# A change to a kernel

A Trainium2 kernel in raw Bass. Each change is traced through the code before it is run; then its result is given, and at the end why.

## The inputs

From the reference program:

~~~python
kernel_name = 'mk_adj_preln_d4_adj_256_8db07b'
~~~

The reference program's inputs, by name, type and shape:

~~~text
x: float32 [128, 64, 256]
adj: float32 [64, 64]
L0_gnn_Wg0: float32 [256, 256]
L0_gnn_bg0: float32 [256]
L0_gnn_Wg1: float32 [256, 256]
L0_gnn_bg1: float32 [256]
L0_gnn_Wih: float32 [4, 1024, 256]
L0_gnn_Whh: float32 [4, 1024, 256]
L0_gnn_bih: float32 [4, 1024]
L0_gnn_bhh: float32 [4, 1024]
L1_gnn_W_lin: float32 [256, 256]
L1_gnn_W_val: float32 [256, 256]
L1_gnn_a: float32 [4, 64]
L1_gnn_W_out: float32 [256, 256]
L1_gnn_src: int32 [512]
L1_gnn_dst: int32 [512]
L2_gnn_W1: float32 [512, 256]
L2_gnn_b1: float32 [512]
L2_gnn_g1: float32 [512]
L2_gnn_be1: float32 [512]
L2_gnn_W2: float32 [256, 512]
L2_gnn_b2: float32 [256]
L2_gnn_g2: float32 [256]
L2_gnn_be2: float32 [256]
L3_gnn_W: float32 [256, 256]
L3_gnn_a: float32 [512, 1]
~~~

## The kernel

This version passes the check below. Parts that the changes do not touch are left out, as marked.

~~~python
from contextlib import ExitStack
import concourse.bass as bass
from concourse import mybir
F32 = mybir.dt.float32
F32R = mybir.dt.float32r
I32 = mybir.dt.int32
ALU = mybir.AluOpType
ACT = mybir.ActivationFunctionType
AX = mybir.AxisListType
P = 128
BATCH, NODES, D = 128, 64, 256
ROWS = BATCH * NODES
KD = D // P
TILE_GRAPHS = P // NODES
GT = 4
GROWS = GT * P
NG = ROWS // GROWS
# ... lines 18 to 23 left out
KH = HID2 // P
# ... lines 25 to 30 left out
NX = 4
# ... lines 32 to 77 left out
class Late:
    ROWS_AT, CONSTS_AT, RANK_AT = 212864, 212352, 208256
    def __init__(self, core, a):
# ... lines 81 to 107 left out
        self.stored = []
class Tables:
    BYTES = 22016
    def __init__(self, core, at, late):
# ... lines 112 to 157 left out
        for g in range(TILE_GRAPHS):
            r = slice(g * NODES, (g + 1) * NODES)
# ... lines 160 to 166 left out
    def __init__(self, eng, sem, n=0):
        self.eng, self.sem, self.n = eng, sem, n
# ... lines 169 to 172 left out
def gcn_phase(core, x, w, bg, adj_t, HT, wih, lstm_first):
    nc = core.nc
    NB = 4
    NI = NG // NB
    STAGES = 4
    with ExitStack() as ctx:
# ... lines 179 to 183 left out
        HI0, LO0, HI1 = (slice(i * P // 4, i * P // 4 + 1) for i in range(3))
# ... lines 185 to 209 left out
        out_done = core.sem("a_out")
# ... lines 211 to 221 left out
        with nc.Block() as block:
            @block.sync
            def _(sp):
                sp.dma_start(xt[0], x[0]).then_inc(x_in[0], 16)
                sp.wait_ge(zeroed, 1)
                for g in range(TILE_GRAPHS):
                    r = slice(g * NODES, (g + 1) * NODES)
# ... lines 229 to 255 left out
            def _(dve):
# ... lines 257 to 263 left out
                def moment(it, b):
# ... lines 265 to 271 left out
                    V.tensor_tensor(ve[b][:, :], ve[b][:, :], mv[b][:, :, 1], ALU.add).then_inc(var_eps, 1)
                def normalise(it, b):
                    dve.wait_ge(rstd_ready, n(it, b))
                    for j in range(GT):
                        last = V.tensor_scalar(xt[b][:, j, :], xt[b][:, j, :], mv[b][:, j, 0:1],
                                               rstd[b][:, j:j + 1], ALU.subtract, ALU.mult)
# ... lines 278 to 285 left out
                def row_sums():
                    lo_rows = slice(P // 4, P // 2)
# ... lines 288 to 312 left out
                def body(it):
                    more = not (isinstance(it, int) and it == NI - 1)
                    for s in range(1, STAGES - 1):
                        for b in range(NB):
# ... lines 317 to 322 left out
                            if not more and s == 2:
                                cols = slice(b * D, (b + 1) * D)
# ... lines 325 to 330 left out
            def _(act):
# ... lines 332 to 335 left out
                def body(it):
# ... lines 337 to 349 left out
                    for b in range(NB):
                        act.wait_ge(mm_done, mm(it, STAGES - 1, b))
                        nc.scalar.activation(HTg[:, :, NB * it + b, :], pV[b], ACT.Relu).then_inc(out_done, 1)
# ... lines 353 to 356 left out
            def _(pe):
# ... lines 358 to 365 left out
                def neighbours(it, s, b, rows):
                    pe.wait_ge(hi_done, half(it, s, b))
                    for k in range(KD):
                        c = slice(k * P, (k + 1) * P)
# ... lines 370 to 373 left out
                def body(it):
                    for b in range(NB):
                        wait(pe, out_done, n(it, b) - NB)
# ... lines 377 to 381 left out
                    for b in range(NB):
                        halves_ready(it, 1, b)
                        for f in range(KD):
                            c = slice(f * P, (f + 1) * P)
# ... lines 386 to 390 left out
                    for b in range(NB):
                        halves_ready(it, 2, b)
                        for j in range(GT):
                            c = slice(j * P, (j + 1) * P)
# ... lines 395 to 405 left out
def lstm_phase(core, wih, whh, bih, bhh, HT, first, spill, spilled, x, tables, late):
    nc = core.nc
    NC4 = 4 * D
    I, F, G, O = range(4)
    SIG = {I: ACT.Sigmoid, F: ACT.Sigmoid, G: ACT.Tanh, O: ACT.Sigmoid}
    with ExitStack() as ctx:
# ... lines 412 to 480 left out
        with nc.Block() as block:
            @block.sync
            def _(sp):
# ... lines 484 to 497 left out
                for i in range(SPILLS):
                    if i == 2:
                        sp.wait_ge(gate_mm, end.gate(1, end.p - 1, 0, 1) + 4)
                        sp.wait_ge(spilled[0], 16)
                        for b in range(2):
                            part = slice(b * GROWS, (b + 1) * GROWS)
# ... lines 504 to 506 left out
                    part = slice(i * rows, (i + 1) * rows)
                    sp.dma_start(spill[:, :, part], HT[:, :, part]).then_inc(spilled[min(i, 1)], 16)
            @block.tensor
            def _(pe):
                for plan in plans:
                    slot = plan.p % 2
                    wait(pe, w_ready, w_count[plan.p - 1])
                    def body(it, plan=plan, slot=slot):
                        for t in range(plan.p):
                            for b in range(2):
                                for s in range(2):
# ... lines 518 to 527 left out
                                    for g in plan.order(t):
                                        c = slice(g * D + s * P, g * D + s * P + P)
# ... lines 530 to 561 left out
            def _(pool):
                for plan in plans[1:]:
                    def body(it, plan=plan):
                        for t in range(1, plan.p):
                            for b in range(2):
                                for s in range(2):
                                    pool.wait_ge(gate_act, plan.gate(it, t, b, s) + 2)
                                    nc.gpsimd.tensor_tensor(gate[s][:, I, 0:plan.n], gate[s][:, I, 0:plan.n],
                                                            gate[s][:, G, 0:plan.n], ALU.mult).then_inc(ig_ready, 1)
# ... lines 571 to 580 left out
            def _(dve):
                dve.wait_ge(bias_in, 32)
                nc.vector.tensor_tensor(bias[:, :, :], bias[:, :, :], bias2[:, :, :], ALU.add).then_inc(bias_ready, 1)
# ... lines 584 to 602 left out
                def sort_keys():
# ... lines 604 to 607 left out
                    V.scalar_tensor_tensor(out=tables.key_row[:, :], in0=tables.src_row[:, :], scalar=float(EDGES),
                                           in1=tables.iota_row[:, :], op0=ALU.mult, op1=ALU.add)
                    link(V.scalar_tensor_tensor(out=tables.key_col[:, :], in0=tables.src_col[:, :], scalar=float(EDGES),
                                                in1=tables.iota_col[:, :], op0=ALU.mult, op1=ALU.add))
# ... lines 612 to 614 left out
                def count_less(first, end):
                    link(V.tensor_reduce(tables.rank[:, first:end], tables.less[:, first:end, :], AX.X, ALU.add))
# ... lines 617 to 620 left out
                def spread_ends():
# ... lines 622 to 625 left out
                    V.tensor_reduce(tab["strip"][:, :], tab["ident"][:, :].rearrange("p (s c) -> p c s", c=SLOTS)[:, 0:HEADS, :],
                                    AX.X, ALU.add)
                    link(V.memset(tab["sign"][:, :, :], 0.0))
                def degrees():
                    link(V.tensor_tensor(tables.eye2[:, :], tab["ident"][:, 0:NODES], tab["ident"][:, NODES:], ALU.add))
                    V.tensor_tensor(tables.an_t2[:, :], tables.an_t2[:, :], tables.eye2[:, :], ALU.add)
                    link(V.tensor_tensor(tables.an[:, :], tables.adj2[:, :], tables.eye2[:, :], ALU.add))
                    link(V.tensor_tensor(tables.diag[:, :], tables.an[:, :], tables.eye2[:, :], ALU.mult))
                    link(V.tensor_tensor(tables.an[:, :], tables.an[:, :], tables.an_t2[:, :], ALU.add))
                    link(V.tensor_tensor(tables.an[:, :], tables.an[:, :], tables.diag[:, :], ALU.subtract))
                    V.tensor_reduce(tables.deg[:, :], tables.an[:, :], AX.X, ALU.add).then_inc(tables.deg_ready, 1)
                def fold():
                    link(V.scalar_tensor_tensor(out=tables.a_abs[:, :], in0=tables.a_row[:, :], scalar=-1.0, in1=tables.a_row[:, :],
                                                op0=ALU.mult, op1=ALU.max))
                    for k in range(KD):
                        V.scalar_tensor_tensor(out=tables.wq[:, k, :], in0=tables.w_raw[:, 0, k, :], scalar=1.0 - LEAK,
                                               in1=tables.a_abs[:, :], op0=ALU.mult, op1=ALU.mult)
                        last = V.scalar_tensor_tensor(out=tables.prod[:, k, :], in0=tables.w_raw[:, 0, k, :], scalar=LEAK,
                                                      in1=tables.a_row[:, :], op0=ALU.mult, op1=ALU.mult)
                    link(last)
                def signs():
                    V.tensor_reduce(tab["wl"][:, :, 0:HEADS], tables.prod[:, :, :].rearrange("p k (h d) -> p k h d", h=HEADS), AX.X, ALU.add)
# ... lines 648 to 650 left out
                    for k in range(KD):
                        for h in range(2):
                            r, col = slice(h * DH, (h + 1) * DH), SLOTS - 2 + h
# ... lines 654 to 658 left out
                def scale_columns():
                    dve.wait_ge(tables.root_ready, 2)
                    link(V.tensor_scalar(tables.scaled[:, :], tables.eye2[:, :], tables.dcol[:, 0:1], None, ALU.mult))
# ... lines 662 to 690 left out
                for plan in plans:
                    n, T = plan.n, plan.p
                    after = plans[plan.p] if plan.p < SKIPS else None
                    def body(it, end=False, plan=plan, after=after, n=n, T=T):
                        for t in range(T):
                            for b in range(2):
                                for s in range(2):
# ... lines 698 to 710 left out
                                    if t == 0:
                                        dve.wait_ge(gate_act, g0 + 2)
                                        nc.vector.tensor_tensor(c, gate[s][:, I, 0:n], gate[s][:, G, 0:n],
                                                                ALU.mult).then_inc(cell_ready, 1)
                                    else:
                                        dve.wait_ge(gate_act, g0 + 3)
                                        nc.vector.tensor_tensor(c, gate[s][:, F, 0:n], c, ALU.mult).then_inc(fc_ready, 1)
                                        dve.wait_ge(fc_ready, plan.later(it, t, b, s) + 1)
                                        dve.wait_ge(ig_ready, plan.later(it, t, b, s) + 1)
                                        nc.vector.tensor_tensor(c, c, gate[s][:, I, 0:n], ALU.add).then_inc(cell_ready, 1)
                                    dve.wait_ge(gate_act, g0 + ng)
                                    dve.wait_ge(tanh_ready, un + 1)
                                    if t == T - 1:
                                        nc.vector.tensor_tensor(plan.windows(it, b, s, t), plan.flat(gate[s][:, O, :]),
                                                                plan.flat(tc[s][:, :]), ALU.mult).then_inc(h_ready, 1)
                                    else:
                                        nc.vector.tensor_tensor(tc[s][:, 0:n], gate[s][:, O, 0:n], tc[s][:, 0:n],
                                                                ALU.mult).then_inc(h_ready, 1)
# ... lines 729 to 756 left out
def edge_attention(core, x, x2, tables, h_rows, spilled, pairs, late):
# ... lines 758 to 760 left out
    NJ = QT // GT
# ... lines 762 to 765 left out
    with ExitStack() as ctx:
# ... lines 767 to 795 left out
        pTr = pT[:, :, :].rearrange("p k (a d) -> p (k a) d", d=D)
# ... lines 797 to 800 left out
        names = ("half_set t1 x1_done stats var_eps rstd_ready normed t2 h_hi h_lo u_mm s_hi  s_lo "
                 "lin_mm lin_row lin_t lin_done z_mm r_done e_mm soft exp_done at_mm "
                 "at_hi at_lo pairs_made full_mm inverse full_done dst_mm dst_done yT_mm y_hi y_lo o_mm x2_done moved").split()
        sem = {n: core.sem("c_" + n) for n in names}
# ... lines 805 to 811 left out
        total, inv = work[:, 2, 0:NODES], work[:, 2, NODES:2 * NODES]
        halves = (slice(0, NODES), slice(NODES, P))
# ... lines 814 to 817 left out
        with nc.Block() as block:
            @block.sync
            def _(sp):
# ... lines 821 to 835 left out
                def body(q, last=False):
# ... lines 837 to 845 left out
                    if last:
                        sp.wait_ge(sem["t2"], NG)
                        for b in range(2):
                            sp.wait_ge(x1_out[b], 16 * NG // 2)
# ... lines 850 to 872 left out
                for b in range(NR):
                    late.stored.append((x1_moved[b], 32 * NQ * NH // NR))
            @block.gpsimd
            def _(pool):
# ... lines 877 to 879 left out
                def normalise(q, m):
# ... lines 881 to 889 left out
                    nc.gpsimd.tensor_tensor(xn[:, NT:, :], xn[:, NT:, :], rstd[:, NT:].unsqueeze(2).to_broadcast(shape),
                                            ALU.mult).then_inc(sem["normed"], 1)
                def make_pairs(first, end):
                    for n in range(first, end):
                        c, half = n // 2, slice(n % 2 * NODES // 2, (n % 2 + 1) * NODES // 2)
                        shape = [P, NODES // 2, NODES]
                        nc.gpsimd.tensor_tensor(pairs[:, c, :].rearrange("p (i j) -> p i j", j=NODES)[:, half, :],
                                                tab["src"][:, c, half].unsqueeze(2).to_broadcast(shape),
                                                tab["dst"][:, c, :].unsqueeze(1).to_broadcast(shape),
                                                ALU.mult).then_inc(sem["pairs_made"], 1)
# ... lines 900 to 916 left out
            def _(pe):
                def turn_back(q, m):
# ... lines 919 to 922 left out
                    for t in range(GT):
                        for k in range(KD):
                            last = nc.tensor.transpose(pTr[:, t, k * P:(k + 1) * P],
# ... lines 926 to 935 left out
                def linear(q, m):
                    G = NJ * q + m
                    pe.wait_ge(sem["h_hi"], G + 1)
                    pe.wait_ge(sem["h_lo"], G + 1)
# ... lines 940 to 950 left out
                def project(q, m, t):
# ... lines 952 to 954 left out
                    c = slice(t * P, (t + 1) * P)
# ... lines 956 to 964 left out
                        nc.tensor.matmul(pZ[i % 2][:, k, :], keys[:, i, k * P:(k + 1) * P], tab["both"][:, :],
                                         start=True, stop=True).then_inc(sem["z_mm"], 1)
# ... lines 967 to 982 left out
                    nc.tensor.matmul(pE, lin[:, 0:P], f32(tab["both"][:, :]), start=False, stop=True).then_inc(sem["e_mm"], 1)
# ... lines 984 to 988 left out
                def fill(q, n):
# ... lines 990 to 995 left out
                    cols = slice(n * EDGES, (n + 1) * EDGES)
# ... lines 997 to 1027 left out
                def project_out(q, h):
# ... lines 1029 to 1033 left out
                    for t in range(GT // 2):
                        for k in range(KD):
                            c = slice((GT // 2 * k + t) * P, (GT // 2 * k + t + 1) * P)
                            last = mm3(nc, pO[b][:, t * D:(t + 1) * D], yT_hi[b][:, c], yT_lo[b][:, c],
                                       tab["wo_hi"][:, k, :], tab["wo_lo"][:, k, :], k == 0, k == KD - 1)
                    last.then_inc(sem["o_mm"], 1)
# ... lines 1040 to 1142 left out
            def _(act):
# ... lines 1144 to 1189 left out
                def body(q, last=False):
# ... lines 1191 to 1199 left out
                    for h in range(NH):
                        act.wait_ge(sem["yT_mm"], NH * q + h + 1)
                        if h >= 2:
                            act.wait_ge(sem["o_mm"], NH * q + h - 1)
# ... lines 1204 to 1223 left out
            def _(dve):
                V = nc.vector
                def add_x(q, m):
                    G = NJ * q + m
                    dve.wait_ge(sem["t1"], G + 1)
                    V.tensor_tensor(xt[m % 2][:, :, :], pTr, xt[m % 2][:, :, :], ALU.add).then_inc(sem["x1_done"], 1)
# ... lines 1230 to 1237 left out
                def moments(q, m):
# ... lines 1239 to 1246 left out
                    V.tensor_tensor(ve[:, :], ve[:, :], mv[:, :, 1], ALU.add).then_inc(sem["var_eps"], 1)
                def normalise(q, m):
# ... lines 1249 to 1251 left out
                    for t in range(NT):
                        last = V.tensor_scalar(xn[:, t, :], xt[m % 2][:, t, :], mv[:, t, 0:1],
                                               rstd[:, t:t + 1], ALU.subtract, ALU.mult)
                    last.then_inc(sem["normed"], 1)
                def lo_halves(q, m):
                    dve.wait_ge(sem["h_hi"], NJ * q + m + 1)
                    V.scalar_tensor_tensor(out=hT_lo[m % 2][:, :, :], in0=pT[:, :, :], scalar=0.0,
                                           in1=f32(hT_hi[m % 2][:, :, :]), op0=ALU.max, op1=ALU.subtract).then_inc(sem["h_lo"], 1)
                def split_lin(q, m):
# ... lines 1261 to 1268 left out
                    tiles = slice(GT * (m % NJ), GT * (m % NJ) + GT)
                    for i, r in enumerate(halves):
                        last = V.tensor_copy(rows[r, i, :, tiles, :], part[r])
# ... lines 1272 to 1283 left out
                def softmax_step(q, n):
                    w = [work[:, i, :] for i in range(4)]
                    cut = tab["cut"]
                    if n == 0:
                        dve.wait_ge(sem["e_mm"], q + 1)
                        ins = V.tensor_tensor(w[0], pE, tab["log_w"][:, :], ALU.add)
                    if n == 1:
                        ins = V.tensor_tensor_scan(w[1], cut[:, 0:EDGES], w[0], 0.0, ALU.add, ALU.max)
                    if n == 2:
                        ins = V.tensor_tensor_scan(w[2][:, ::-1], cut[:, EDGES:0:-1], w[1][:, ::-1], 0.0, ALU.add, ALU.max)
# ... lines 1294 to 1301 left out
                def share(q, n):
                    rows, nodes = pD[n % (2 * KD)].rearrange("p (i j) -> p i j", j=NODES), slice(n * IF, (n + 1) * IF)
                    at = SOFT * q + 4 + 2 * n
                    dve.wait_ge(sem["full_mm"], NF * q + n + 1)
                    V.tensor_reduce(total[:, nodes], rows, AX.X, ALU.add).then_inc(sem["soft"], 1)
# ... lines 1307 to 1309 left out
                    V.reciprocal(inv[:, nodes], total[:, nodes]).then_inc(sem["inverse"], 1)
                    dve.wait_ge(sem["inverse"], NF * q + n + 1)
                    V.tensor_tensor(full[:, n * EDGES:(n + 1) * EDGES].rearrange("p (i j) -> p i j", j=NODES), rows,
                                    inv[:, nodes].unsqueeze(2).to_broadcast([P, IF, NODES]), ALU.mult).then_inc(sem["full_done"], 1)
# ... lines 1314 to 1347 left out
                def body(q, last=False):
# ... lines 1349 to 1360 left out
                    def add_out(h):
                        dve.wait_ge(sem["o_mm"], NH * q + h + 1)
                        dve.wait_ge(x1_moved[h % NR], 32 * ((NH // NR) * q + h // NR) + 16)
                        part = x1[h % NR][:, :, :].rearrange("p a d -> p (a d)")
                        V.tensor_tensor(part, pO[h % 2], part, ALU.add).then_inc(sem["x2_done"], 1)
                    lo_of_sums(0)
                    for h in range(NH):
                        if h + 1 < NH:
                            lo_of_sums(h + 1)
                        add_out(h)
# ... lines 1371 to 1375 left out
                def edge_rows():
                    V.tensor_tensor(tab["both"][:, :], oh_s, oh_d, ALU.add)
                    dve.wait_ge(tables.products, CHOSEN)
                    V.tensor_tensor(picked, pZ[0][0:NODES, 0, :], oh_d[0:NODES, :], ALU.mult).then_inc(tables.made, 1)
                    V.scalar_tensor_tensor(out=late.hat[:, :], in0=tables.an_t2[:, :], scalar=tables.dcol[:, 0:1],
                                           in1=pE[:, 0:NODES], op0=ALU.mult, op1=ALU.mult).then_inc(tables.made, 1)
# ... lines 1382 to 1384 left out
                    link(V.tensor_scalar(tab["cut"][:, :], tab["cut"][:, :], 1.0, BIG, ALU.subtract, ALU.mult))
                def edge_weight():
                    dve.wait_ge(tables.products, WEIGHED)
                    V.tensor_scalar(weight, pZ[0][:, 1, :], LOG_EPS, None, ALU.add).then_inc(tables.made, 1)
# ... lines 1389 to 1423 left out
def conv_first(core, x2, H1, st1, W2, mhalf, late):
    nc = core.nc
    NI = NG // 2
    with ExitStack() as ctx:
# ... lines 1428 to 1439 left out
        pW = ps("d_pW", [P, KH, GROWS])
        names = ("half_set step w1_ready hat_ready stats var_eps rstd_ready normed "
                 "h_done agg_mm g_hi_done g_lo_done w1_mm h1_done").split()
        sem = {n: core.sem("d_" + n) for n in names}
        H1g = H1.rearrange("p k (g c) -> p k g c", c=GROWS)
        with nc.Block() as block:
            @block.sync
            def _(sp):
                for stored, count in late.stored:
                    sp.wait_ge(stored, count)
# ... lines 1450 to 1455 left out
            def _(pool):
# ... lines 1457 to 1461 left out
                with pool.Fori(0, NG) as g:
                    root(g)
            @block.tensor
            def _(pe):
# ... lines 1466 to 1474 left out
                def aggregate(g, b):
                    pe.wait_ge(sem["h_done"], g + 1)
                    for k in range(KD):
                        c = slice(k * P, (k + 1) * P)
# ... lines 1479 to 1482 left out
                def first(g, b):
                    pe.wait_ge(sem["g_hi_done"], g + 1)
                    pe.wait_ge(sem["g_lo_done"], g + 1)
                    for m in range(KH):
                        wait(pe, sem["h1_done"], KH * (g - 1) + m + 1)
                        c = slice(m * P, (m + 1) * P)
                        for k in range(KD):
                            last = mm3(nc, pW[:, m, :], w1_hi[:, k, c], w1_lo[:, k, c], g_hi[b][:, k, :], g_lo[b][:, k, :],
# ... lines 1491 to 1493 left out
                first(NG - 1, 1)
            @block.scalar
            def _(act):
                act.wait_ge(late.cols_in, 16 * len(late.cols))
                def keep(g, first, end):
                    for m in range(first, end):
                        act.wait_ge(sem["w1_mm"], KH * g + m + 1)
                        nc.scalar.activation(H1g[:, m, g, :], pW[:, m, :], ACT.Identity, bias=b1[:, m:m + 1])\
# ... lines 1502 to 1507 left out
                def body(it):
                    for b in range(2):
# ... lines 1510 to 1514 left out
                        if not (isinstance(g, int) and g == NG - 1):
# ... lines 1516 to 1519 left out
                keep(NG - 1, 0, KH)
            @block.vector
            def _(dve):
                V = nc.vector
                link = Chain(dve, sem["step"])
                def moments(g, b):
# ... lines 1526 to 1536 left out
                    V.tensor_tensor(ve[:, :], ve[:, :], mv[:, :, 1], ALU.add).then_inc(sem["var_eps"], 1)
                def normalise(g, b):
# ... lines 1539 to 1541 left out
                    for t in range(GT):
                        last = V.tensor_scalar(xn[b][:, t, :], xt[b][:, t, :], mv[:, t, 0:1], rstd[:, t:t + 1],
                                               ALU.subtract, ALU.mult)
# ... lines 1545 to 1555 left out
                for g in range(TILE_GRAPHS):
                    r = slice(g * NODES, (g + 1) * NODES)
# ... lines 1558 to 1563 left out
                def body(it):
                    for b in range(2):
                        g = 2 * it + b
                        if not (isinstance(g, int) and g == NG - 1):
# ... lines 1568 to 1574 left out
                        if not (isinstance(g, int) and g >= NG - 2):
                            moments(g + 2, b)
                        if isinstance(g, int) and g == NG - 2:
                            split_w2()
                both_ends(dve, NI, body)
                for g in (NG - 2, NG - 1):
                    for m in range(KH):
                        measure(g, m)
def row_buffers(H1):
    free = H1[:, KD:, :].rearrange("p k (g t d) -> p (k g) t d", t=GT, d=D)
    return ([free[:, at + b] for b in range(n)] for at, n in ((0, NX), (NX, 2), (NX + 2, 2)))
def conv_second(core, a, x2, H1, st1, st2, W2, mhalf, late):
    nc = core.nc
    NI = NG // 2
    with ExitStack() as ctx:
# ... lines 1590 to 1598 left out
        names = "consts cleared folds halves first_relu first_lo step affine_ready relu_done hi_done lo_done o_mm o_done".split()
        sem = {n: core.sem("f_" + n) for n in names}
# ... lines 1601 to 1607 left out
        with nc.Block() as block:
            @block.sync
            def _(sp):
                for t, src in loads:
                    sp.dma_start(t, src).then_inc(sem["consts"], 16)
                sp.wait_ge(sem["relu_done"], NG)
# ... lines 1614 to 1616 left out
            def _(pool):
# ... lines 1618 to 1626 left out
                for i in range(2):
                    wait(pool, sem["folds"], i)
                    nc.gpsimd.tensor_tensor(late.prod[:, :, :], late.w_raw[:, :, :],
                                            late.a_row[:, i, :].unsqueeze(1).to_broadcast([P, KD, D]), ALU.mult).then_inc(sem["cleared"], 1)
# ... lines 1631 to 1633 left out
            def _(dve):
# ... lines 1635 to 1639 left out
                V.tensor_scalar(ve[:, :], mv[:, :, 1], EPS, None, ALU.add).then_inc(late.var_eps, 1)
                dve.wait_ge(late.rstd, 1)
                link(V.tensor_tensor(scale[:, :], g1[:, :], rstd[:, :], ALU.mult))
                link(V.tensor_tensor(moved[:, :], mv[:, :, 0], scale[:, :], ALU.mult))
                V.tensor_tensor(shift[:, :], be1[:, :], moved[:, :], ALU.subtract).then_inc(sem["affine_ready"], 1)
                def split(g, b):
                    dve.wait_ge(sem["relu_done"], g + 1)
                    wait(dve, sem["o_mm"], g - 1)
                    V.tensor_copy(r_hi[b][:, :, :], r[b][:, :, :]).then_inc(sem["hi_done"], 1)
                    dve.wait_ge(sem["hi_done"], g + 1)
                    V.tensor_tensor(r_lo[b][:, :, :], r[b][:, :, :], f32(r_hi[b][:, :, :]), ALU.subtract)\
                        .then_inc(sem["lo_done"], 1)
# ... lines 1652 to 1668 left out
                def fold(i):
                    dve.wait_ge(sem["cleared"], CLEARED + i + 1)
                    V.tensor_reduce(late.wa[:, :, i:i + 1], late.prod[:, :, :], AX.X, ALU.add).then_inc(sem["folds"], 1)
                def last_weights():
                    pair = slice(S1, 2 * S2, S2)
# ... lines 1674 to 1677 left out
                    for h in range(TILE_GRAPHS):
                        rows = slice(h * NODES, (h + 1) * NODES)
                        V.tensor_scalar(late.mask[rows, :, rows], late.adj2[rows, :].unsqueeze(1).to_broadcast([NODES, GT, NODES]),
                                        0.0, MASK, ALU.is_equal, ALU.mult)
                split_first()
                def body(it):
                    for b in range(2):
                        g = 2 * it + b
                        if not (isinstance(g, int) and g == NG - 1):
                            split(g + 1, 1 - b)
                        if isinstance(g, int) and g == NG - 2:
# ... lines 1689 to 1695 left out
                measure(NG - 1)
            @block.scalar
            def _(act):
# ... lines 1699 to 1707 left out
                def keep(g, b):
                    wait(act, sem["o_done"], g)
                    act.wait_ge(sem["o_mm"], g + 1)
# ... lines 1711 to 1716 left out
                def body(it):
                    for b in range(2):
                        g = 2 * it + b
                        if not (isinstance(g, int) and g >= NG - 2):
# ... lines 1721 to 1723 left out
                            act.wait_ge(sem["consts"], 16 * len(loads))
                            nc.scalar.activation(late.w_hi[:, :, :], late.w_raw[:, :, :], ACT.Copy).then_inc(sem["halves"], 1)
                            nc.scalar.activation(late.ident_r[:, :], late.ident[:, :], ACT.Copy)
                both_ends(act, NI, body)
            @block.tensor
            def _(pe):
                def body(it):
                    for b in range(2):
                        g = 2 * it + b
                        first = isinstance(g, int) and g == 0
                        if not first:
                            pe.wait_ge(sem["lo_done"], g + 1)
                        wait(pe, sem["o_done"], g - 1)
                        for m in range(KD):
                            c = slice(m * P, (m + 1) * P)
                            for k in range(KH):
                                if first and m == 0:
                                    if k < KH - 1:
                                        pe.wait_ge(sem["first_lo"], k + 1)
                                    else:
                                        pe.wait_ge(sem["lo_done"], 1)
                                last = mm3(nc, pO[b][:, m, :], W2[0][:, k, c], W2[1][:, k, c], r_hi[b][:, k, :],
                                           r_lo[b][:, k, :], k == 0, k == KH - 1)
                        last.then_inc(sem["o_mm"], 1)
                peeled(pe, NI, body)
def dense_attention(core, x2, out, H1, st2, mhalf, late):
    nc = core.nc
    NI = NG // NX
    with ExitStack() as ctx:
        sb, ps = allocator(nc, ctx)
        ident, ident_r, w_hi, w_lo, wa_hi, wa_lo, mask = (late.ident, late.ident_r, late.w_hi, late.w_lo, late.wa_hi, late.wa_lo,
                                                          late.mask)
        g2, be2, own, other = late.cols["g2"], late.cols["be2"], late.own, late.other
        mv2, ve2, rstd2 = sb("e_mv2", [P, KD, 2]), sb("e_ve2", [P, KD]), sb("e_rstd2", [P, KD])
        scale, shift, moved = sb("e_scale", [P, KD]), sb("e_shift", [P, KD]), sb("e_moved", [P, KD])
        y = sb("e_y", [P, KD, GROWS])
        x3, xt, res = row_buffers(H1)
        xn = sb("e_xn", [P, GT, D])
        st, mv, ve, rstd = sb("e_st", [P, GT, 6]), sb("e_mv", [P, GT, 2]), sb("e_ve", [P, GT]), sb("e_rstd", [P, GT])
        off = sb("e_off", [P, GT])
        hT_hi, hT_lo = ([sb(f"e_hT{n}{b}", [P, KD, GROWS], F32R) for b in range(2)] for n in ("hi", "lo"))
        v = [sb(f"e_v{b}", [P, GT, D]) for b in range(2)]
        e = sb("e_e", [P, GT, NODES])
        top, total, inv = sb("e_top", [P, GT]), sb("e_total", [P, GT]), [sb(f"e_inv{b}", [P, GT]) for b in range(2)]
        prob = sb("e_prob", [P, GT, P])
        probT = sb("e_probT", [P, GT, P])
        pT = ps("e_pT", [P, KD, GROWS])
# ... lines 1771 to 1779 stand in the diff
        H1g = H1.rearrange("p k (g c) -> p k g c", c=GROWS)
        blocks = [slice(h * NODES, (h + 1) * NODES) for h in range(TILE_GRAPHS)]
        SOFT = 5
        def exists(g):
            return not isinstance(g, int) or 0 <= g < NG
        def steps(eng, step):
            def body(it):
                for b in range(NX):
                    step(NX * it + b, b)
            both_ends(eng, NI, body)
        with nc.Block() as block:
            @block.sync
            def _(sp):
                def step(g, b):
                    if exists(g + 2):
                        sp.wait_ge(sem["x3_done"], g + 1)
                        sp.dma_start(xt[b % 2], x2[g + 2]).then_inc(landed[b % 2], 16)
                    if exists(g - 2):
# ... lines 1798 to 1808 stand in the diff
                nc.gpsimd.tensor_tensor(rstd2[:, :], ve2[:, :], mhalf[:, 0:KD], ALU.pow).then_inc(late.rstd, 1)
                def root(g):
                    pool.wait_ge(sem["var_eps"], g + 1)
                    wait(pool, sem["normed"], g)
                    nc.gpsimd.tensor_tensor(rstd[:, :], ve[:, :], mhalf[:, :], ALU.pow).then_inc(sem["rstd_ready"], 1)
                peeled(pool, NG, root)
            @block.tensor
            def _(pe):
                def rows(g):
                    pe.wait_ge(sem["y_done"], g + 1)
                    if isinstance(g, int) and g <= 2:
                        wait(pe, sem["h_lo"], min(g, 1))
                        wait(pe, sem["x3_done"], g)
                    else:
                        pe.wait_ge(sem["h_lo"], g - 1)
                    for t in range(GT):
                        for k in range(KD):
                            last = nc.tensor.transpose(pTr[:, t, k * P:(k + 1) * P], y[:, k, t * P:(t + 1) * P], ident[:, :])
                    last.then_inc(sem["t1"], 1)
                def turn(g):
                    pe.wait_ge(sem["normed"], g + 1)
                    if not (isinstance(g, int) and g == 0):
                        pe.wait_ge(sem["x3_done"], g + 2 if exists(g + 1) else NG)
                    for t in range(GT):
                        for k in range(KD):
                            last = nc.tensor.transpose(pT[:, k, t * P:(t + 1) * P], xn[:, t, k * P:(k + 1) * P], ident[:, :])
                    last.then_inc(sem["t2"], 1)
                def rank_rows(g, b):
                    hi, lo = hT_hi[b % 2], hT_lo[b % 2]
                    pe.wait_ge(sem["h_lo"], g + 1)
                    pe.wait_ge(sem["h_hi"], g + 1)
                    wait(pe, sem["e_done"], 2 * g)
                    flat = pS[:, :, :].rearrange("p t r -> p (t r)")
                    for k in range(KD):
                        last = mm3(nc, flat, wa_hi[:, k, :], wa_lo[:, k, :], hi[:, k, :], lo[:, k, :], k == 0, k == KD - 1)
                    last.then_inc(sem["rank_mm"], 1)
                def score(g):
                    pe.wait_ge(sem["own_done"], g + 1)
                    pe.wait_ge(sem["other_done"], g + 1)
                    nc.tensor.matmul(pS[:, :, :].rearrange("p t r -> p (t r)"), ident_r[:, :],
                                     mask[:, :, :].rearrange("p t r -> p (t r)"), start=True, stop=False)
                    for t in range(GT):
                        c = slice(t * P, (t + 1) * P)
                        last = nc.tensor.matmul(pS[:, t, :], own[:, c], other[:, c], start=False, stop=t == GT - 1)
                    last.then_inc(sem["s_mm"], 1)
                def project(g, b, tiles):
                    hi, lo = hT_hi[b % 2], hT_lo[b % 2]
                    wait(pe, sem["v_done"], g)
                    for t in tiles:
                        c = slice(t * P, (t + 1) * P)
                        for k in range(KD):
                            last = mm3(nc, pW[:, t, :], hi[:, k, c], lo[:, k, c], w_hi[:, k, :], w_lo[:, k, :],
                                       k == 0, k == KD - 1)
                    if GT - 1 in tiles:
                        last.then_inc(sem["w_mm"], 1)
                def attend(g, b):
                    pe.wait_ge(sem["v_done"], g + 1)
                    pe.wait_ge(sem["p_done"], g + 1)
                    wait(pe, sem["out_done"], g)
                    for t in range(GT):
                        last = nc.tensor.matmul(pO[:, t, :], probT[:, t, :], v[b % 2][:, t, :], start=True, stop=True)
                    last.then_inc(sem["o_mm"], 1)
                def turn_prob(g):
                    pe.wait_ge(sem["exp_done"], 2 * g + 2)
                    wait(pe, sem["p_done"], g)
                    for t in range(GT):
                        last = nc.tensor.transpose(pP[:, t, :], prob[:, t, :], ident[:, :])
                    last.then_inc(sem["t3"], 1)
                rows(0)
                turn(0)
                rows(1)
                rows(2)
                def step(g, b):
                    rank_rows(g, b)
                    project(g, b, range(GT // 2))
                    if exists(g + 1):
                        turn(g + 1)
                    score(g)
                    project(g, b, range(GT // 2, GT))
                    if exists(g - 1):
                        attend(g - 1, b - 1)
# ... lines 1890 to 1897 stand in the diff
                    wait(act, sem["t1"], g)
                    for k in range(KD):
                        last = nc.scalar.activation(y[:, k, :], H1g[:, k, g, :], ACT.Identity, bias=shift[:, k:k + 1],
                                                    scale=scale[:, k:k + 1])
                    last.then_inc(sem["y_done"], 1)
                def normalise(g, b):
                    act.wait_ge(sem["off_ready"], g + 1)
                    wait(act, sem["t2"], g)
                    for t in range(GT):
                        last = nc.scalar.activation(xn[:, t, :], x3[b % NX][:, t, :], ACT.Identity, bias=off[:, t:t + 1],
                                                    scale=rstd[:, t:t + 1])
                    last.then_inc(sem["normed"], 1)
                def relu(g, b):
                    act.wait_ge(sem["t2"], g + 1)
                    wait(act, sem["w_mm"], g - 1)
                    nc.scalar.activation(hT_hi[b % 2][:, :, :], pT[:, :, :], ACT.Relu).then_inc(sem["h_hi"], 1)
                act.wait_ge(sem["step"], KD + 3)
                second_norm(0)
                normalise(0, 0)
                second_norm(1)
                relu(0, 0)
                normalise(1, 1)
                second_norm(2)
                def step(g, b):
                    act.wait_ge(sem["rank_mm"], g + 1)
                    nc.scalar.activation(own[S1:S1 + 1, :], pS[S1:S1 + 1, :, :].rearrange("p t r -> p (t r)"), ACT.Copy)\
                        .then_inc(sem["own_done"], 1)
                    if exists(g + 3):
                        second_norm(g + 3)
                    act.wait_ge(sem["s_mm"], g + 1)
                    wait(act, sem["exp_done"], 2 * g)
                    for r in blocks:
                        nc.scalar.activation(e[r, :, :], pS[r, :, r], ACT.Copy).then_inc(sem["e_done"], 1)
                    if exists(g + 1):
                        relu(g + 1, b + 1)
                    act.wait_ge(sem["soft"], SOFT * g + 3)
                    wait(act, sem["t3"], g)
                    for r in blocks:
                        nc.scalar.activation(prob[r, :, r], e[r, :, :], ACT.Exp).then_inc(sem["exp_done"], 1)
                    act.wait_ge(sem["w_mm"], g + 1)
                    wait(act, sem["o_mm"], g - 1)
                    nc.scalar.activation(v[b % 2][:, :, :], pW[:, :, :], ACT.Copy).then_inc(sem["v_done"], 1)
                    if exists(g + 2):
                        normalise(g + 2, b + 2)
                    act.wait_ge(sem["t3"], g + 1)
                    nc.scalar.activation(probT[:, :, :], pP[:, :, :], ACT.Copy).then_inc(sem["p_done"], 1)
                steps(act, step)
            @block.vector
            def _(dve):
# ... lines 1947 to 1950 left out
                V.tensor_scalar(ve2[:, :], mv2[:, :, 1], EPS, None, ALU.add).then_inc(late.var_eps, 1)
                dve.wait_ge(late.rstd, 2)
                link(V.tensor_tensor(scale[:, :], g2[:, :], rstd2[:, :], ALU.mult))
                link(V.tensor_tensor(moved[:, :], mv2[:, :, 0], scale[:, :], ALU.mult))
                link(V.tensor_tensor(shift[:, :], be2[:, :], moved[:, :], ALU.subtract))
                def add_x(g, b):
                    dve.wait_ge(landed[b % 2], 8 * (g - b % 2) + 16)
                    dve.wait_ge(sem["t1"], g + 1)
                    wait(dve, sem["out_done"], g - 3)
                    V.tensor_tensor(x3[b % NX], pTr, xt[b % 2], ALU.add).then_inc(sem["x3_done"], 1)
                def measure(g, b):
                    dve.wait_ge(sem["x3_done"], g + 1)
                    for t in range(GT):
                        last = V.bn_stats(st[:, t, :], x3[b % NX][:, t, :])
# ... lines 1965 to 1972 left out
                    V.tensor_tensor(ve[:, :], ve[:, :], mv[:, :, 1], ALU.add).then_inc(sem["var_eps"], 1)
                def offset(g):
                    dve.wait_ge(sem["rstd_ready"], g + 1)
                    wait(dve, sem["normed"], g)
                    V.scalar_tensor_tensor(out=off[:, :], in0=mv[:, :, 0], scalar=-1.0, in1=rstd[:, :], op0=ALU.mult,
                                           op1=ALU.mult).then_inc(sem["off_ready"], 1)
                def lo_halves(g, b):
                    dve.wait_ge(sem["h_hi"], g + 1)
                    V.scalar_tensor_tensor(out=hT_lo[b % 2][:, :, :], in0=pT[:, :, :], scalar=0.0, in1=f32(hT_hi[b % 2][:, :, :]),
                                           op0=ALU.max, op1=ALU.subtract).then_inc(sem["h_lo"], 1)
                def add_out(g, b):
                    dve.wait_ge(sem["o_mm"], g + 1)
                    if not (isinstance(g, int) and g < 2):
                        dve.wait_ge(stored[b % 2], 8 * (g - b % 2))
                    for t in range(GT):
                        last = V.scalar_tensor_tensor(out=res[b % 2][:, t, :], in0=pO[:, t, :], scalar=inv[b % 2][:, t:t + 1],
                                                      in1=x3[b % NX][:, t, :], op0=ALU.mult, op1=ALU.add)
                    last.then_inc(sem["out_done"], 1)
                add_x(0, 0)
                measure(0, 0)
                V.memset(prob[:, :, :], 0.0)
                offset(0)
                lo_halves(0, 0)
                add_x(1, 1)
                measure(1, 1)
                offset(1)
                def step(g, b):
                    n = [0]
                    def link(ins):
                        n[0] += 1
                        ins.then_inc(sem["soft"], 1)
                        dve.wait_ge(sem["soft"], SOFT * g + n[0])
                    if exists(g + 2):
                        add_x(g + 2, b + 2)
                    dve.wait_ge(sem["own_done"], g + 1)
                    V.tensor_copy(other[S2:S2 + 1, :], pS[S2:S2 + 1, :, :].rearrange("p t r -> p (t r)"))\
                        .then_inc(sem["other_done"], 1)
                    if exists(g + 2):
                        measure(g + 2, b + 2)
                    dve.wait_ge(sem["e_done"], 2 * g + 2)
                    link(V.scalar_tensor_tensor(out=e[:, :, :], in0=e[:, :, :], scalar=LEAK, in1=e[:, :, :],
                                                op0=ALU.mult, op1=ALU.max))
                    link(V.tensor_reduce(top[:, :], e[:, :, :], AX.X, ALU.max))
                    link(V.tensor_tensor(e[:, :, :], e[:, :, :], top[:, :].unsqueeze(2).to_broadcast([P, GT, NODES]), ALU.subtract))
                    if exists(g + 2):
                        offset(g + 2)
                    if exists(g + 1):
                        lo_halves(g + 1, b + 1)
                    dve.wait_ge(sem["exp_done"], 2 * g + 2)
                    link(V.tensor_reduce(total[:, :], prob[:, :, :], AX.X, ALU.add))
# ... lines 2023 to 2030 stand in the diff
        H1 = sb("H1", [P, KH, ROWS])[:, :, :]
        mhalf = sb("half", [P, GT])
        st1, st2 = sb("st1", [P, KH, NG, 6]), sb("st2", [P, KD, NG, 6])
        with ExitStack() as inner:
            sb2, _ = allocator(core.nc, inner)
            W2 = [sb2(f"w2_{n}", [P, KH, D], F32R) for n in ("hi", "lo")]
            conv_first(core, x2, H1, st1, W2, mhalf, late)
            conv_second(core, a, x2, H1, st1, st2, W2, mhalf, late)
        dense_attention(core, x2, out, H1, st2, mhalf, late)
def build(nc, args):
    with ExitStack() as ctx:
        core = Core(nc, ctx)
        def groups(rows):
            return rows.rearrange("(g t p) d -> g p t d", t=GT, p=P)
        x = groups(args["x"].rearrange("b n d -> (b n) d"))
        out = groups(args["out"].rearrange("b n d -> (b n) d"))
        x2 = groups(nc.dram_tensor("x2_scratch", [ROWS, D], F32).ap())
        with ExitStack() as first:
            at = -(-nc.sbuf_base // 32) * 32
            HT = first.enter_context(nc.sbuf_tensor("HT", [P, KD, ROWS], F32))[:, :, :]
            pairs = nc.alloc_sbuf_tensor_at("edge_pairs", [P, EC, NODES * NODES], F32R, offset=at)[:, :, :]
            spill = nc.dram_tensor("h_scratch", [P, KD, ROWS], F32).ap()
            spilled = [core.sem(f"h_spilled_{n}") for n in ("first", "rest")]
            late = Late(core, args)
            tables = Tables(core, at + 4 * KD * ROWS, late)
            with ExitStack() as lstm:
                ahead = lstm_first_weights(allocator(nc, lstm)[0])
                gcn_phase(core, x, args["gcn_w"], args["gcn_b"], args["adj_t"], HT, args["wih"], ahead)
                lstm_phase(core, args["wih"], args["whh"], args["bih"], args["bhh"], HT, ahead, spill, spilled,
                           x, tables, late)
            attention_layer(core, x, x2, spill.rearrange("p k (g c) -> p k g c", c=GROWS), spilled, pairs, tables, late)
        later_layers(core, args, x2, out, late)
def layouts(inp):
    import numpy as np
    def chunks(w):
        return np.ascontiguousarray(w.reshape(-1, P, w.shape[1]).transpose(1, 0, 2))
    def alike(v):
        return np.ascontiguousarray(np.broadcast_to(v.reshape(1, -1), (P, v.size)))
    def columns(v):
        return np.ascontiguousarray(v.reshape(-1, P).T)
    def gates(b):
        return np.ascontiguousarray(b.reshape(SKIPS, -1, P).transpose(2, 0, 1))
    i = {k: np.asarray(v) for k, v in inp.items()}
    edge = np.arange(EDGES, dtype=np.float32)
    return {
        "x": i["x"], "adj": i["adj"], "adj_t": np.ascontiguousarray(i["adj"].T), "ident": np.eye(P, dtype=np.float32),
# ... lines 2077 to 2104 left out
~~~

## The check

Each version is built for the chip and then run in the instruction-level simulator with its race detector on. The run must end, and the outputs must be finite and agree with the reference within bounds. A version can fail by a data race, a semaphore race, a deadlock, NaN or inf, wrong values, a read of memory that it has not written, or a refusal by the build. The simulator fills memory that was never written with NaN and refuses most reads of bytes that still belong to an earlier tile.

## Change 1, to the kernel above

~~~diff
--- before.py
+++ after.py
@@ -1771,9 +1771,11 @@
         pW, pO = ps("e_pW", [P, GT, D]), ps("e_pO", [P, GT, D])
         pS, pP = ps("e_pS", [P, GT, P]), ps("e_pP", [P, GT, P])
         pTr = pT[:, :, :].rearrange("p k (a d) -> p (k a) d", d=D)
+        def tail_bank(t):
+            return (pTr if t < KD else pW)[:, KD * (t % KD), :]
         names = ("step y_done t1 x3_done stats var_eps "
                  "rstd_ready off_ready normed t2 h_hi h_lo w_mm rank_mm own_done other_done s_mm e_done v_done soft exp_done t3 "
-                 "p_done o_mm out_done").split()
+                 "p_done o_mm out_done tail_mm tail_done").split()
         sem = {n: core.sem("e_" + n) for n in names}
         landed = late.again_in
         stored = [core.sem(f"e_stored{b}") for b in range(2)]
@@ -1798,11 +1800,14 @@
                         sp.wait_ge(sem["out_done"], g - 1)
                         sp.dma_start(out[g - 2], res[b % 2]).then_inc(stored[b % 2], 16)
                 steps(sp, step)
-                for g in range(NG - 2, NG):
-                    sp.wait_ge(sem["out_done"], g + 1)
-                    sp.dma_start(out[g], res[g % 2]).then_inc(stored[g % 2], 16)
-                for b in range(2):
-                    sp.wait_ge(stored[b], 16 * NG // 2)
+                sp.wait_ge(sem["out_done"], NG - 1)
+                sp.dma_start(out[NG - 2], res[NG % 2]).then_inc(stored[NG % 2], 16)
+                for i in range(2):
+                    tiles = slice(i * GT // 2, (i + 1) * GT // 2)
+                    sp.wait_ge(sem["tail_done"], i + 1)
+                    sp.dma_start(out[NG - 1][:, tiles, :], res[(NG - 1) % 2][:, tiles, :]).then_inc(stored[(NG - 1) % 2], 16)
+                sp.wait_ge(stored[NG % 2], 16 * NG // 2)
+                sp.wait_ge(stored[(NG - 1) % 2], 16 * NG // 2 + 16)
             @block.gpsimd
             def _(pool):
                 pool.wait_ge(late.var_eps, 2)
@@ -1890,8 +1895,15 @@
                     if exists(g + 3):
                         rows(g + 3)
                     turn_prob(g)
+                def attend_last():
+                    pe.wait_ge(sem["v_done"], NG)
+                    pe.wait_ge(sem["p_done"], NG)
+                    pe.wait_ge(sem["h_lo"], NG)
+                    for t in range(GT):
+                        nc.tensor.matmul(tail_bank(t), probT[:, t, :], v[(NG - 1) % 2][:, t, :], start=True, stop=True)\
+                            .then_inc(sem["tail_mm"], 1)
                 steps(pe, step)
-                attend(NG - 1, NX - 1)
+                attend_last()
             @block.scalar
             def _(act):
                 def second_norm(g):
@@ -2023,8 +2035,17 @@
                     link(V.reciprocal(inv[b % 2][:, :], total[:, :]))
                     if exists(g - 1):
                         add_out(g - 1, b - 1)
+                def add_last():
+                    b = NG - 1
+                    dve.wait_ge(stored[b % 2], 16 * (NG // 2 - 1))
+                    for t in range(GT):
+                        dve.wait_ge(sem["tail_mm"], t + 1)
+                        last = V.scalar_tensor_tensor(out=res[b % 2][:, t, :], in0=tail_bank(t), scalar=inv[b % 2][:, t:t + 1],
+                                                      in1=x3[b % NX][:, t, :], op0=ALU.mult, op1=ALU.add)
+                        if t % 2:
+                            last.then_inc(sem["tail_done"], 1)
                 steps(dve, step)
-                add_out(NG - 1, NX - 1)
+                add_last()
 def later_layers(core, a, x2, out, late):
     with ExitStack() as ctx:
         sb, _ = allocator(core.nc, ctx)
~~~

### Trace

**Step 1. Hunks in order.**
- Names: `tail_bank(t)` picks slices of `pTr` or `pW`. Semaphores `tail_mm` and `tail_done` are added.
- SP tail: the last two stores become one whole store (group 14) and two half stores (group 15). The waits on `out_done`, `tail_done` and `stored` change.
- PE tail: `attend(15, 3)` becomes `attend_last()`, with four matmuls into `tail_bank(t)`, each incrementing `tail_mm`.
- DVE tail: `add_out(15, 3)` becomes `add_last()`, which reads `tail_bank(t)` and increments `tail_done` at t=1 and t=3.

Constants: ROWS=8192, GROWS=512, NG=16, KD=2, GT=4, NX=4.

**Step 2. Shapes and banks of `tail_bank`.** `pT` is [128,2,512] fp32, 4096 bytes, two banks. `pTr` views it as [128,4,256], so slices 0-1 lie in its first bank and 2-3 in its second. `KD * (t % KD)` gives 0,2,0,2:
- t=0: `pTr[:,0]`, pT bank 0
- t=1: `pTr[:,2]`, pT bank 1
- t=2: `pW[:,0]`, pW bank 0
- t=3: `pW[:,2]`, pW bank 1

Printed PSUM tensors take 2+2+2+1+1=8 banks, so each starts on a bank boundary. Each output is [128,256] fp32, 1 KiB, inside one bank. The operands are `probT[:, t, :]` [128,128] and `v` [128,256], as in `attend`. No space is added.

**Step 3. Can PE overwrite pT while someone still reads it?** The last writers are `rows(15)` at PE step 12 and `turn(15)` at PE step 14, both earlier on the PE queue. The readers are:
- `add_x(15)` on DVE in step 13
- `relu(15)` on ACT in step 14
- `lo_halves(15)` on DVE in step 14

`attend_last` waits `h_lo >= 16`. That increment comes from `lo_halves(15)`, which itself waits `h_hi >= 16`, so ACT's read is covered. `add_x(15)` is covered by a chain: `turn(15)` at PE step 14 waits `x3_done` at 16 (`g + 2 if exists(g + 1)`, with g=15, takes NG). All three readers precede the tail matmuls.

**Step 4. pW.** It is written by `project(15, ...)` on PE. It is read only by ACT's copy into `v`, which increments `v_done`. `pe.wait_ge(sem["v_done"], NG)` waits for the 16th copy, which is after the last read. It also covers the data in `v[15 % 2 = 1]`.

**Step 5. probT.** ACT writes it for group 15 after `t3 >= 16`, and `turn_prob(15)` is the last item of PE step 15, after `attend(14)`. PE then waits `p_done >= 16`. The Trainium skill's tensor engine page says matmuls start and complete in program order, so `attend(14)`'s read finishes before `t3` reaches 16.

**Step 6. Removed waits of `attend(15)`.** These were `v_done 16`, `p_done 16` and `out_done 15`. The first two remain. The third guarded pO against `add_out(14)`. The new matmuls do not write pO, so nothing needs it.

**Step 7. Does a PE write collide with a DVE read in one bank?** DVE reads bank t after `tail_mm >= t+1`, while PE may be writing t+1 and later, which are other banks. The Trainium skill's PSUM page makes bank × quadrant the collision unit, and the four banks are distinct. With pTr[:,0] and pTr[:,1] it would have collided; the factor KD prevents that. `add_out(14)` on DVE reads pO meanwhile, also another bank. ACT has no work left after its `p_done` copy of pP.

**Step 8. Accumulation bits.** Every tail matmul has `start=True, stop=True` in its own bank, and no group is open there. The clear affects nothing later.

**Step 9. DVE operands.** For b=15: `x3[15 % 4 = 3]`, `inv[1]` and `res[1]` match the old `add_out(15, 3)`. `inv[1]` comes from `link(V.reciprocal(...))` in step 15, and link waits for its completion. `x3[3]` was waited on by `measure(15)` through `x3_done >= 16`. Only in0 is PSUM, so the instruction is legal.

**Step 10. Is `res[1]` free?** Stores on `stored[1]` before the tail are groups 1,3,...,13: seven, 112. `dve.wait_ge(stored[1], 16 * 7)` equals 112, matching the old 8*(15-1). SP issues group 13 at step 15 after `out_done >= 14`, which DVE reached in step 14. The tail stores start only after `tail_done`, which follows this wait, so no other increment can meet 112.

**Step 11. `tail_done`.** The increments sit at t=1 and t=3, totals 1 and 2, and SP waits 1 then 2. Does t=1's increment cover t=0's write? The skill calls the Vector queue strict FIFO, with a pipeline flush between ops. Both instructions have the same operand quadrants, and t=1's completion stands behind t=0's. The half store 0:2 reads bytes disjoint from DVE's writes to tiles 2 and 3.

**Step 12. SP counts.** `out_done` now reaches 15: `add_out(14)` in DVE step 15 is the last. SP waits 15, then stores `res[16 % 2 = 0]` for group 14. `stored[0]` gets eight stores, 128, and the final wait is 128. `stored[1]` gets 112+16+16=144, and the final wait is 128+16=144. Two half stores share the semaphore in flight, but the only wait after them is for the full total, so partial increments cannot satisfy it. `out[15][:, tiles, :]` and `res[1][:, tiles, :]` are both [128,2,256].

**Step 13. Other waiters on changed totals.** `o_mm` stops at 15. ACT waits at most g-1=14, and `add_out(14)` waits 15. `out_done` elsewhere is waited at 15 or less (`attend(14)` at 14, `add_x(15)` at 12). Nobody waits for 16.

**Step 14. Deadlock.** `v_done 16` needs `w_mm 16` (PE step 15) and `o_mm 14`. `p_done 16` needs `t3 16` (PE step 15), which needs `exp_done 32` from ACT step 15, which needs `soft 78` from DVE step 15. `h_lo 16` comes in DVE step 14. None needs the tail. `add_out(14)` waits `stored[0] >= 112`, groups 0 to 12, all issued by SP step 14. No cycle.

**Step 15. Semaphore supply.** Two more are allocated. The printed name lists give 37+14+13+28=92; the remaining allocations are partly left out, and the core has 256, of which some are reserved. Printed lines give no sign of shortage.

**Step 16. Weighing.** No fault was found. The riskiest new access is the t=0 matmul into pT bank 0, closed by `pe.wait_ge(sem["h_lo"], NG)`. Next is the overlap of PE writes with DVE reads, closed by the four-bank spread. The forecast is that the version passes.

Verdict before the run: it passes the check (chance of passing: 95 in 100).

### Result

The version passed the check. It also gave the right result on a Trainium2 chip.

## Why change 1 passed

A near version failed with a data race:

~~~text
PsumBankConflict: PSUM bank conflict (core 0): DVE READ(e_pT) and the earlier PE WRITE(e_pT) both use PSUM bank 0, partitions 0-31, and nothing orders them: the earlier instruction is PE instruction #10505 and engine DVE is only synchronized with PE instructions through #10504.
Prior Instruction I-14881 :  PE Matmult out=[dt.float32@e_pT_set+256:[[1024, 128], [1, 256]]] in=[dt.float32@e_v1_set+256:[[1024, 128], [1, 256]], dt.float32@e_probT_set+128:[[512, 128], [1, 128]]] start_tensor_calc=True stop_tensor_calc=True tile_size=(128, 128) tile_position=(0, 0)  update:S[e_tail_mm]++1
[cut]
~~~

From that version to this one:

~~~diff
--- before.py
+++ after.py
@@ -1772,4 +1772,6 @@
         pS, pP = ps("e_pS", [P, GT, P]), ps("e_pP", [P, GT, P])
         pTr = pT[:, :, :].rearrange("p k (a d) -> p (k a) d", d=D)
+        def tail_bank(t):
+            return (pTr if t < KD else pW)[:, KD * (t % KD), :]
         names = ("step y_done t1 x3_done stats var_eps "
                  "rstd_ready off_ready normed t2 h_hi h_lo w_mm rank_mm own_done other_done s_mm e_done v_done soft exp_done t3 "
@@ -1899,5 +1901,5 @@
                     pe.wait_ge(sem["h_lo"], NG)
                     for t in range(GT):
-                        nc.tensor.matmul(pTr[:, t, :], probT[:, t, :], v[(NG - 1) % 2][:, t, :], start=True, stop=True)\
+                        nc.tensor.matmul(tail_bank(t), probT[:, t, :], v[(NG - 1) % 2][:, t, :], start=True, stop=True)\
                             .then_inc(sem["tail_mm"], 1)
                 steps(pe, step)
@@ -2039,5 +2041,5 @@
                     for t in range(GT):
                         dve.wait_ge(sem["tail_mm"], t + 1)
-                        last = V.scalar_tensor_tensor(out=res[b % 2][:, t, :], in0=pTr[:, t, :], scalar=inv[b % 2][:, t:t + 1],
+                        last = V.scalar_tensor_tensor(out=res[b % 2][:, t, :], in0=tail_bank(t), scalar=inv[b % 2][:, t:t + 1],
                                                       in1=x3[b % NX][:, t, :], op0=ALU.mult, op1=ALU.add)
                         if t % 2:
~~~

The tightest place is the overlap at the tail. PE issues four matmuls back to back, each raising `tail_mm`, while DVE starts on tile t after `dve.wait_ge(sem["tail_mm"], t + 1)`. Nothing holds PE back until DVE has read, so every matmul still in flight must be in another bank.

`(pTr if t < KD else pW)[:, KD * (t % KD), :]` ensures that. Slices 0 and 2 of each 4 KiB tensor fall in its two 2 KiB banks, so the tiles take four different banks.

The near version used `pTr[:, t, :]` on both engines. Tiles 0 and 1 then share the first bank of `e_pT`. The message names PE #10505, writing `e_pT_set+256`, which is tile 1. DVE is synchronized only through #10504, likely tile 0's matmul, so the read is likely tile 0's.

The deciding rule is in the message and in the Trainium skill's PSUM page: accesses by two engines to one bank and quadrant need ordering, even at disjoint columns.

Taking over the old banks is safe too. `pe.wait_ge(sem["h_lo"], NG)` follows the last readers of `pT`, and `pe.wait_ge(sem["v_done"], NG)` follows the last read of `pW`.

The trace in hindsight. Step 7 decided it, with steps 3 and 4 clearing the earlier readers; step 7 also foretold the near version's collision.

Step 15 is false: "37+14+13+28=92". The last list has 27 names with the two added, so the sum is 91. The step also leans on left-out allocations; the build accepted the count.

Step 11 is false in "a pipeline flush between ops" as support. The Trainium skill says an instruction that is not held starts earlier, and the matching quadrants point to not held. The flush is no data-visibility fence either. Strict FIFO remains; the simulator accepted `tail_done`, and the chip run gave right values.

The other counts hold: 112, 128, 144 and 78.

To carry over. When matmuls that are handed over one at a time run ahead of a Vector reader, map each output slice to its 2 KiB PSUM bank: disjoint columns of one bank and quadrant still conflict unless a wait orders them.
